# A change to a kernel

A Trainium2 kernel in raw Bass. Each change is traced through the code before it is run; then its result is given, and at the end why.

## The inputs

From the reference program:

~~~python
kernel_name = 'mk_seq_preln_d2_jaxref_r8_1499e8'
~~~

The reference program's inputs, by name, type and shape:

~~~text
L0_attn_hidden_states: float32 [4, 1024, 128]
L0_attn_wq: float32 [128, 128]
L0_attn_bq: float32 [128]
L0_attn_wk: float32 [128, 128]
L0_attn_bk: float32 [128]
L0_attn_wv: float32 [128, 128]
L0_attn_bv: float32 [128]
L0_attn_wo: float32 [128, 128]
L0_attn_bo: float32 [128]
L0_attn_wfq: float32 [128, 128]
L0_attn_bfq: float32 [128]
L0_attn_wfg: float32 [128, 128]
L0_attn_bfg: float32 [128]
L0_attn_up: float32 [16, 1, 8]
L0_attn_uz: float32 [16, 1, 8]
L0_ffn_gate_w: float32 [64, 128]
L0_ffn_gate_b: float32 [64]
L0_ffn_w1: float32 [64, 88, 128]
L0_ffn_w2: float32 [64, 128, 88]
L0_ffn_w3: float32 [64, 88, 128]
L0_ffn_ws1: float32 [176, 128]
L0_ffn_ws2: float32 [128, 176]
L0_ffn_ws3: float32 [176, 128]
L1_attn_ln1_g: float32 [128]
L1_attn_ln1_b: float32 [128]
L1_attn_wq: float32 [128, 128]
L1_attn_wk: float32 [128, 128]
L1_attn_wv: float32 [128, 128]
L1_attn_wo: float32 [128, 128]
L1_attn_bo: float32 [128]
L1_attn_ln2_g: float32 [128]
L1_attn_ln2_b: float32 [128]
L1_attn_w_ff1: float32 [128, 512]
L1_attn_b_ff1: float32 [512]
L1_attn_w_ff2: float32 [512, 128]
L1_attn_b_ff2: float32 [128]
L1_attn_w_d: float32 [128, 128]
L1_attn_b_d: float32 [128]
L1_ffn_router_w: float32 [8, 128]
L1_ffn_gate_w: float32 [8, 128, 256]
L1_ffn_gate_b: float32 [8, 256]
L1_ffn_up_w: float32 [8, 128, 256]
L1_ffn_up_b: float32 [8, 256]
L1_ffn_down_w: float32 [8, 256, 128]
L1_ffn_down_b: float32 [8, 128]
~~~

## The kernel

This version passes the check below. Parts that the changes do not touch are left out, as marked.

~~~python
from contextlib import ExitStack
import concourse.bass as bass
from concourse import mybir
F32 = mybir.dt.float32
F32R = mybir.dt.float32r
BF16 = mybir.dt.bfloat16
I32 = mybir.dt.int32
U32 = mybir.dt.uint32
ALU = mybir.AluOpType
ACT = mybir.ActivationFunctionType
X_AXIS = mybir.AxisListType.X
P = 128
D = 128
B, S = 4, 1024
NT = B * S // P
TB = S // P
H0, DH0 = 16, 8
GH = 4
NG = H0 // GH
R = 32
EPS = 1e-5
START = 1
def stand_alone(eng):
    eng.nop(nofuse=True)
class Steps:
    def __init__(self, eng, sem, base=0, alone=False):
        self.eng, self.sem, self.base, self.alone, self.n = eng, sem, base, alone, 0
# ... lines 28 to 37 left out
def project_batches(nc, t, sem, ps):
    ctx = ExitStack()
    with ctx:
        def sb(name, shape, dt=F32):
            return ctx.enter_context(nc.sbuf_tensor(name, shape, dt))
# ... lines 43 to 48 left out
        stats = sb("stats", [P, TB, 6])
        mv = sb("mv", [P, TB, 2])
# ... lines 51 to 62 left out
        X, qkv, gco = t["X"], t["qkv"], t["gco"]
        loaded, own, rst, trd, act, pe = (sem(n) for n in (
# ... lines 65 to 96 left out
        def _(dve):
            dve.wait_ge(loaded, N_LOADED)
# ... lines 99 to 102 left out
            with dve.Fori(0, B) as b:
# ... lines 104 to 119 left out
                for i in range(TB):
                    dve.wait_ge(tok, b * TB + i + 1)
                    dve.tensor_tensor(qkv[:, b * TB + i, :], ps[4 + i % 2][:, 0:3 * D], biases[:],
                                      ALU.add).then_inc(evac, 1)
# ... lines 124 to 136 left out
        def _(a):
            a.wait_ge(loaded, N_LOADED)
            with a.Fori(0, B) as b:
# ... lines 140 to 142 left out
                for c in range(2):
                    a.wait_ge(pe, b * PE_STEPS + 2)
                    s.done(a.activation(qT[:, c * 512:(c + 1) * 512], ps[2 + c][:], ACT.Identity,
                                        bias=cols[:, 0:1]))
                a.wait_ge(pe, b * PE_STEPS + 4)
                a.wait_ge(own, 3 + b * DVE_STEPS + TB + 5)
                for c in range(2):
                    s.done(a.activation(cT[:, c * 512:(c + 1) * 512], ps[2 + c][:], ACT.Tanh,
                                        bias=cbias[:, 1:2]))
# ... lines 152 to 156 left out
        def _(e):
            e.wait_ge(loaded, N_LOADED)
# ... lines 159 to 185 left out
                e.wait_ge(evac, b * TB + TB)
def attend(nc, t, sem, ps):
    ctx = ExitStack()
    with ctx:
        def sb(name, shape, dt=F32):
            return ctx.enter_context(nc.sbuf_tensor(name, shape, dt))
        STEPS = 16
# ... lines 193 to 199 stand in the diff
        vaug = [sb(f"vaug{i}", [P, TB, GH, R]) for i in range(NG)]
        qT = [sb(f"aqT{i}", [P, S], F32R) for i in range(NG)]
        kT = [sb(f"akT{i}", [P, GH, S], F32R) for i in range(NG)]
        probs = sb("probs", [P, 4, 2, QH])
        mx, rowmax = sb("mx", [P, TB, GH, 2]), sb("rowmax", [P, TB, GH])
        mrow = sb("mrow", [P, TB, GH, R], F32R)
        scaled = sb("scaled", [P, TB, R])
        kconst = sb("kconst", [P, TB, 8])
        ctxT = [sb(f"ctxT{i}", [P, QH]) for i in range(2)]
        zeros = sb("zeros", [P, 512])
        qscale = sb("qscale", [P, TB])
        rden = sb("rden", [P, 2, 4, GH])
        qkv, gco, att = t["qkv"], t["gco"], t["att"]
# ... lines 213 to 221 stand in the diff
        def maxima(at, u):
            return [(at + (2 * j + c) * 0.225, "X", u, (j // TB, j % TB, c))
                    for j in range(GH * TB) for c in range(2)]\
                + halves(at + 14.8, "M", u)
        FIRST = sorted(halves(0, "Q", 0) + halves(0, "K", 0) + maxima(0.1, 0) + halves(5.2, "Q", 1)
                       + halves(7.4, "K", 1), key=lambda x: x[0])
        def batch_events(last):
            out = []
            for g in range(NG):
                k = g * STEPS
                if not (last and g + 1 == NG):
                    out += maxima(k + 0.1, g + 1)
                if not (last and g + 2 >= NG):
                    out += halves(k + 5.2, "Q", g + 2) + halves(k + 7.4, "K", g + 2)
# ... lines 236 to 240 left out
        NF, NE = len(FIRST), len(batch_events(False))
        NFD, NED = by_dve(FIRST), by_dve(batch_events(False))
        assert NE % NB == 0
        class Events:
# ... lines 245 to 250 left out
            def bank(self, n):
                return tp[(n + (NF if self.follows else 0)) % NB]
# ... lines 253 to 255 left out
        def _(sp):
            for counter in (tp_full, pv_done, tp_free, p_ready, half_copied, qk_copied):
                sp.sem_inc(counter, START)
            sp.dma_start(kconst[:], t["kconst"]).then_inc(ld, 16)
            sp.wait_ge(init, INIT)
            rows = t["ybuf"].rearrange("(p n) d -> p (n d)", p=P)
            n = rows.shape[1] // zeros.shape[1]
            for i in range(n):
                sp.dma_start(rows[:, bass.ts(i, zeros.shape[1])], zeros[:]).then_inc(zeroed, 16)
            sp.wait_ge(zeroed, 16 * n)
        POOL_STEPS = 14
        M_STEPS = 3
# ... lines 268 to 282 stand in the diff
            for v in vaug:
                s.done(pool.memset(v[:, :, :, DH0:DH0 + 1], 1.0))
            s.settle()
            assert s.n == POOL_FIRST
            def build(b, u):
                g = u % NG
                unit = b * NG + u
                s = Steps(pool, pool_own, POOL_FIRST + unit * POOL_STEPS, alone=True)
                tiles = bass.ds((b + u // NG) * TB, TB)
# ... lines 292 to 296 left out
                if u == 1:
                    pool.wait_ge(qk_copied, START + 4)
                if u >= 2:
                    pool.wait_ge(dve_own, M_STEPS * (unit - 1))
                    pool.wait_ge(pv_done, START + (b * NG + max(u - NG + 1, 0)) * STEPS)
# ... lines 302 to 329 left out
        def _(e):
            def turned(b, kind, u, c):
                return START + (b * NG + u) * 4 + (2 if kind == "K" else 0) + c + 1
            def event(b, ev, n):
                _, kind, u, at = ev.events[n]
                bank = ev.bank(n)
                if n < NB:
                    if ev.follows:
                        e.wait_ge(tp_free, ev.emptied(0))
                        e.wait_ge(qk_copied, START + (b * NG + 2) * 4)
                elif ev.events[n - NB][1] in "QK":
                    e.wait_ge(qk_copied, turned(b, *ev.events[n - NB][1:]))
                else:
                    e.wait_ge(tp_free, ev.emptied(n - NB + 1))
                if kind == "C":
                    e.wait_ge(half_copied, START + b * 2 * NG + u + 1)
# ... lines 346 to 348 left out
                elif kind == "X":
                    h, i, c = at
                    if (h, i, c) == (0, 0, 0):
                        e.wait_ge(qk_copied, START + (b * NG + u + 1) * 4)
                    last = e.matmul(bank[:], qT[u % NG][:, i * P:(i + 1) * P],
                                    kT[u % NG][:, h, c * 512:(c + 1) * 512], start=True, stop=True)
                else:
                    if kind == "M":
                        e.wait_ge(dve_own, (b * NG + u + 1) * M_STEPS)
                    else:
                        e.wait_ge(pool_own, POOL_FIRST + (b * NG + u + 1) * POOL_STEPS)
# ... lines 360 to 364 left out
                last.then_inc(tp_full, 1)
# ... lines 366 to 375 left out
            def values_step(b, k):
                g, hf, kt = k // STEPS, k // 8 % 2, k % 8
                e.wait_ge(p_ready, START + b * 2 * BS + 2 * k + 2)
                if kt == 0:
                    e.wait_ge(half_copied, START + b * 2 * NG + 2 * g + hf)
# ... lines 381 to 385 left out
            def batch(b, last):
# ... lines 387 to 392 left out
                for k in range(BS + 1):
                    if k < BS:
                        if k % STEPS == 0:
                            m = [x[1:3] for x in ev.events].index(("M", k // STEPS)) + 2 if k else 0
                            e.wait_ge(tp_free, ev.emptied(m))
# ... lines 398 to 405 left out
            first = Events(FIRST)
# ... lines 407 to 412 left out
        def _(a):
            def operands(b, ev, n):
                _, kind, u, c = ev.events[n]
                bank, half = ev.bank(n), slice(c * 512, (c + 1) * 512)
                a.wait_ge(tp_full, START + ev.passed(n) + 1)
# ... lines 418 to 423 left out
                last.then_inc(qk_copied, 1)
            def context(b, u):
                a.wait_ge(pv_done, START + b * BS + 8 * (u + 1))
                a.activation(ctxT[u % 2][:], ctxp[:], ACT.Copy).then_inc(half_copied, 1)
            def batch(b, last):
                ev = Events(batch_events(last), b)
                turns = [n for n, x in enumerate(ev.events) if x[1] in "QK"]
                for n in range(2 * BS):
                    a.wait_ge(s_ready, b * 2 * BS + n + 1)
                    if n % 2 == 0:
                        a.wait_ge(pv_done, START + b * BS + max(n // 2 - 1, 0))
                    a.activation(probs[:, n % 4, :, :], scores[:, n % 2, :, :], ACT.Exp)\
                        .then_inc(p_ready, 1)
                    while turns and n % 2 and ev.events[turns[0]][0] < n // 2 + 1:
                        operands(b, ev, turns.pop(0))
# ... lines 439 to 449 stand in the diff
        @block.vector
# ... lines 451 to 456 stand in the diff
                bank = ev.bank(n)
                if kind in "QK":
                    return
                if kind == "M":
                    if at == 0:
                        dve.wait_ge(tp_free, ev.emptied(n))
                        s = Steps(dve, dve_own, (b * NG + u) * M_STEPS)
                        s.do(dve.tensor_tensor(rowmax[:], mx[:, :, :, 0], mx[:, :, :, 1], ALU.max))
                        s.do(dve.tensor_copy(mrow[:, :, :, 30], rowmax[:]))
                        s.do(dve.tensor_tensor(mrow[:, :, :, 31], rowmax[:], f32(mrow[:, :, :, 30]),
                                               ALU.subtract))
                        assert s.n == M_STEPS
                dve.wait_ge(tp_full, START + ev.passed(n) + 1)
                if kind == "C":
                    v = bank[:].rearrange("p (i h r) -> p i h r", i=4, h=GH)
                    dve.reciprocal(rden[:, u % 2], v[:, :, :, DH0]).then_inc(dve_c, 1)
                    dve.wait_ge(dve_c, b * 2 * NG + u + 1)
# ... lines 474 to 476 left out
                    dve.tensor_tensor(o, v[:, :, :, 0:DH0],
                                      rden[:, u % 2].unsqueeze(3).broadcast_to([P, 4, GH, DH0]),
                                      ALU.mult).then_inc(tp_free, 1)
                elif kind == "X":
                    h, i, c = at
                    dve.reduce_max(mx[:, i, h, c:c + 1], bank[:], X_AXIS).then_inc(tp_free, 1)
                else:
                    q = qT[u % NG][:, at * 512:(at + 1) * 512]
                    dve.tensor_tensor(q, f32(q), bank[:], ALU.add).then_inc(tp_free, 1)
# ... lines 486 to 489 left out
            first = Events(FIRST)
            for n in range(NF):
                event(0, first, n)
            with dve.Fori(0, B - 1) as b:
                batch(b, False)
            batch(B - 1, True)
CH = 4
NC = NT // CH
E0, K0, CAP, I0 = 64, 6, 64, 88
# ... lines 499 to 504 stand in the diff
    s.do(dve.tensor_tensor(tmp[:, 1, :], stats[:, :, 2], stats[:, :, 5], ALU.add))
    s.done(dve.tensor_scalar(mv[:, 0, :], mv[:, 0, :], 0.5, None, ALU.mult))
    s.done(dve.tensor_scalar(tmp[:, 1, :], tmp[:, 1, :], 1.0 / D, EPS, ALU.mult, ALU.add))
    s.do(dve.scalar_tensor_tensor(out=tmp[:, 0, :], in0=tmp[:, 0, :], scalar=0.25, in1=tmp[:, 0, :],
                                  op0=ALU.mult, op1=ALU.mult))
    s.do(dve.tensor_tensor(mv[:, 1, :], tmp[:, 0, :], tmp[:, 1, :], ALU.add))
STATS_STEPS = 7
def output_projection(nc, t, sem, ps):
    ctx = ExitStack()
    with ctx:
        def sb(name, shape, dt=F32):
            return ctx.enter_context(nc.sbuf_tensor(name, shape, dt))
# ... lines 517 to 519 left out
        stats, tmp = sb("stats3", [P, NT, 6]), sb("tmp3", [P, 2, NT])
        X, att, mv = t["X"], t["att"], t["mv"]
        loaded, biased, taken, turned, turned_sb, proj, added, own, varr = (sem("p3_" + n) for n in (
# ... lines 523 to 526 left out
        def _(sp):
            for counter in (turned, added):
                sp.sem_inc(counter, START)
            sp.dma_start(wo[:], t["wo"]).then_inc(loaded, 16)
            sp.dma_start(bo[:], t["bo"].partition_broadcast(P)).then_inc(loaded, 16)
        @block.gpsimd
        def _(pool):
            pool.wait_ge(loaded, 32)
            with pool.Fori(0, NC) as c:
                pool.tensor_tensor(X[:, bass.ds(c * CH, CH), :], X[:, bass.ds(c * CH, CH), :],
                                   bo[:].unsqueeze(1).broadcast_to([P, CH, D]), ALU.add).then_inc(biased, 1)
            pool.wait_ge(own, STATS_STEPS)
            pool.tensor_tensor(mv[:, 1, :], mv[:, 1, :], t["neg_half"][:, 0:NT], ALU.pow).then_inc(varr, 1)
            pool.wait_ge(varr, 1)
        @block.scalar
        def _(a):
            with a.Fori(0, NC // 2) as c2:
                for i in range(2):
                    c = 2 * c2 + i
                    a.wait_ge(turned, START + c)
                    a.activation(ctile[:, i, :, :], att[:, bass.ds(c * CH, CH), :], ACT.Copy).then_inc(taken, 1)
                    a.wait_ge(turned, START + c + 1)
                    a.activation(cT[:, i, :], ps[i][:], ACT.Copy).then_inc(turned_sb, 1)
        @block.tensor
        def _(e):
            e.wait_ge(loaded, 32)
            with e.Fori(0, NC // 2) as c2:
                for i in range(2):
# ... lines 555 to 557 left out
                        last = e.transpose(ps[i][:, k * P:(k + 1) * P], ctile[:, i, k, :], t["ident"][:])
                    last.then_inc(turned, 1)
                    e.wait_ge(turned_sb, c + 1)
                    e.wait_ge(added, START + c)
# ... lines 562 to 566 left out
        def _(dve):
            with dve.Fori(0, NC // 2) as c2:
                for i in range(2):
# ... lines 570 to 572 left out
                    xc = X[:, bass.ds(c * CH, CH), :]
                    dve.tensor_tensor(xc, xc, ps[2 + i][:].rearrange("p (k d) -> p k d", k=CH),
                                      ALU.add).then_inc(added, 1)
                    dve.wait_ge(added, START + c + 1)
                    for k in range(CH):
                        dve.bn_stats(stats[:, c * CH + k, :], X[:, c * CH + k, :]).then_inc(t["stat_sem"], 1)
            dve.wait_ge(t["stat_sem"], NT)
            finish_stats(dve, Steps(dve, own), stats, mv, tmp, NT)
def gate_and_shared(nc, t, sem, ps):
    ctx = ExitStack()
    with ctx:
        def sb(name, shape, dt=F32):
            return ctx.enter_context(nc.sbuf_tensor(name, shape, dt))
# ... lines 586 to 591 left out
        mx, den = sb("gmx", [P, 2, CH]), sb("gden", [P, 2, CH])
# ... lines 593 to 599 left out
        X, mv, keys = t["X"], t["mv"], t["keys"]
        (loaded, norm, turned, turned_sb, up, sil, hrd, down, gat, ex, own, kt, stored, ysum) = (
            sem("p4_" + n) for n in ("loaded", "x_normed", "turned", "turned_copied", "up_done", "silu_done",
# ... lines 603 to 607 left out
        FIRST = 2
# ... lines 609 to 669 left out
        def _(dve):
# ... lines 671 to 674 left out
            def normalise(c, i):
                for k in range(CH):
                    tile = c * CH + k
                    last = dve.tensor_scalar(xrow[:, i, k, 0:D], X[:, tile, :], mv[:, 0, bass.ds(tile, 1)],
                                             mv[:, 1, bass.ds(tile, 1)], ALU.subtract, ALU.mult)
                last.then_inc(norm, 1)
            with dve.Fori(0, NC // 2) as c2:
                for i in range(2):
# ... lines 683 to 715 left out
                    xc = X[:, bass.ds(c * CH, CH), :]
# ... lines 717 to 721 left out
def pick_slots(nc, t, sem, ps):
    ctx = ExitStack()
    with ctx:
        def sb(name, shape, dt=F32):
            return ctx.enter_context(nc.sbuf_tensor(name, shape, dt))
# ... lines 727 to 729 left out
        first = sb("firstk", [P, CAP])
# ... lines 731 to 734 left out
        own, turned = sem("p5_dve_steps"), sem("p5_turned")
# ... lines 736 to 762 left out
def routed_experts(nc, t, sem, ps):
    ctx = ExitStack()
    with ctx:
        def sb(name, shape, dt=F32):
            return ctx.enter_context(nc.sbuf_tensor(name, shape, dt))
        GT = 4
# ... lines 769 to 781 left out
        dst = sb("dstf", [P, GT])
        wl, ixr, gth, turned, turned_sb, up, sil, hrd, down, own, sct, yrd = (sem("p6_" + n) for n in (
# ... lines 784 to 800 left out
        def _(pool):
# ... lines 802 to 809 left out
            with pool.Fori(0, NGR // 2) as g2:
                for i in range(2):
# ... lines 812 to 814 left out
                    pool.tensor_copy(sidx[i][:], gidx[:, bass.ds(g * GT, GT)]).then_inc(ixr, 1)
# ... lines 816 to 827 left out
        def _(a):
            with a.Fori(0, NGR // 2) as g2:
                for i in range(2):
                    g = 2 * g2 + i
                    a.wait_ge(turned, g + 1)
                    a.activation(xT[:], ps[0][:], ACT.Copy).then_inc(turned_sb, 1)
# ... lines 834 to 836 left out
        def _(e):
            with e.Fori(0, NGR // 2) as g2:
                for i in range(2):
# ... lines 840 to 843 left out
                    last.then_inc(turned, 1)
# ... lines 845 to 890 left out
FF = 4 * D
E1, F1 = 8, 256
KSCALE = DH1 ** -0.25
def rstd_of(pool, t, own, steps, ready):
    pool.wait_ge(own, steps)
    pool.tensor_tensor(t["mv"][:, 1, :], t["mv"][:, 1, :], t["neg_half"][:, 0:NT], ALU.pow).then_inc(ready, 1)
def normalise_chunk(dve, out, src, mv, c):
    for k in range(CH):
        tile = c * CH + k
# ... lines 900 to 927 stand in the diff
            rstd_of(pool, t, own, 2 * STATS_STEPS, var1)
# ... lines 929 to 938 stand in the diff
                    last.then_inc(summed, 1)
                    dve.wait_ge(summed, START + c + 1)
                    xc = X[:, bass.ds(c * CH, CH), :]
                    dve.tensor_tensor(xc, xc, ysum[:], ALU.add).then_inc(added, 1)
                    dve.wait_ge(added, c + 1)
                    for k in range(CH):
                        dve.bn_stats(stats[:, c * CH + k, :], X[:, c * CH + k, :]).then_inc(stat, 1)
            dve.wait_ge(stat, NT)
            finish_stats(dve, Steps(dve, own), stats, mv, tmp, NT)
            dve.wait_ge(var1, 1)
            with dve.Fori(0, NC) as c:
                normalise_chunk(dve, XO[:, bass.ds(c * CH, CH), :], X, mv, c).then_inc(nrm, 1)
                dve.wait_ge(nrm, c + 1)
                for k in range(CH):
                    dve.bn_stats(stats[:, c * CH + k, :], XO[:, c * CH + k, :]).then_inc(stat, 1)
            dve.wait_ge(stat, 2 * NT)
            finish_stats(dve, Steps(dve, own, STATS_STEPS), stats, mv, tmp, NT)
def linear_attention(nc, t, sem, ps):
    ctx = ExitStack()
    with ctx:
        def sb(name, shape, dt=F32):
            return ctx.enter_context(nc.sbuf_tensor(name, shape, dt))
        CB = TB // CH
        wk, wqv, wo, bo = sb("wk1", [P, D]), sb("wqv1", [P, 2 * D]), sb("wo1", [P, D]), sb("bo1", [P, D])
        lncol = sb("ln1col", [P, 2])
        block32 = sb("block32", [P, D])
        h = sb("h1", [P, 2, CH, D])
        hT = sb("h1T", [P, 2, CH * P])
# ... lines 967 to 974 left out
        stats, tmp = sb("stats8", [P, NT, 6]), sb("tmp8", [P, 2, NT])
        XO, mv = t["XO"], t["mv"]
        ld, own, nrm, act, pe, biased, stat, rst, own2 = (sem("p8_" + n) for n in (
            "loaded", "dve_steps", "normed", "act_steps", "pe_steps", "xo_biased", "stats", "rstd_ready",
# ... lines 979 to 982 left out
        def _(sp):
            for dst, n in ((wk[:], "l1_wk"), (wqv[:, 0:D], "l1_wq"), (wqv[:, D:2 * D], "l1_wv"),
                           (wo[:], "l1_wo"), (block32[:], "block32")):
                sp.dma_start(dst, t[n]).then_inc(ld, 16)
            sp.dma_start(bo[:], t["l1_bo"].partition_broadcast(P)).then_inc(ld, 16)
            for i, n in enumerate(("ln1_g", "ln1_b")):
                sp.dma_start(lncol[:, i:i + 1], t[n].rearrange("(p a) -> p a", a=1)).then_inc(ld, 16)
# ... lines 990 to 995 stand in the diff
                xc = XO[:, bass.ds(b * TB, TB), :]
                pool.tensor_tensor(xc, xc, bo[:].unsqueeze(1).broadcast_to([P, TB, D]), ALU.add)\
                    .then_inc(biased, 1)
            rstd_of(pool, t, own2, STATS_STEPS, rst)
            pool.wait_ge(rst, 1)
        @block.tensor
        def _(e):
            e.wait_ge(ld, LOADED)
            with e.Fori(0, B) as b:
                a0, d0 = b * ACT_STEPS, b * DVE_STEPS
                for c in range(CB):
                    e.wait_ge(nrm, b * CB + c + 1)
                    for k in range(CH):
                        last = e.transpose(ps[0][:, k * P:(k + 1) * P], h[:, c, k, :], t["ident"][:])
                    last.then_inc(pe, 1)
                    e.wait_ge(act, a0 + 4 * c + 1)
                    e.matmul(ps[1][:], wk[:], hT[:, c, :], start=True, stop=True).then_inc(pe, 1)
# ... lines 1013 to 1043 left out
        def _(a):
            a.wait_ge(ld, LOADED)
# ... lines 1046 to 1069 left out
        def _(dve):
            dve.wait_ge(ld, LOADED)
            with dve.Fori(0, B) as b:
                a0, p0 = b * ACT_STEPS, b * PE_STEPS
                s = Steps(dve, own, b * DVE_STEPS)
                for c in range(CB):
                    normalise_chunk(dve, h[:, c, :, :], XO, mv, b * CB + c).then_inc(nrm, 1)
# ... lines 1077 to 1110 left out
                for c in range(CB):
                    xc = XO[:, bass.ds(b * TB + c * CH, CH), :]
                    s.done(dve.tensor_tensor(xc, xc, ps[6 + c][:].rearrange("p (k d) -> p k d", k=CH),
                                             ALU.add))
                s.settle()
                for k in range(TB):
                    dve.bn_stats(stats[:, b * TB + k, :], XO[:, b * TB + k, :]).then_inc(stat, 1)
                assert s.n == DVE_STEPS, (s.n, DVE_STEPS)
            dve.wait_ge(stat, NT)
            finish_stats(dve, Steps(dve, own2), stats, mv, tmp, NT)
def feed_forward(nc, t, sem, ps):
    ctx = ExitStack()
    with ctx:
        def sb(name, shape, dt=F32):
            return ctx.enter_context(nc.sbuf_tensor(name, shape, dt))
        NF = FF // P
# ... lines 1127 to 1134 stand in the diff
        X, XO, mv = t["X"], t["XO"], t["mv"]
        ld, nrm, turned, hts, f1, gl, f2, ysum, yturned, yts, d1, xs, stat, own, rst, yb_r, xb_r = (
            sem("p9_" + n) for n in (
                "loaded", "normed", "turned", "turned_copied", "ff1_done", "gelu_done", "ff2_done",
                "y_summed", "y_turned", "y_copied", "wd_done", "x_added", "stats", "dve_steps",
                "rstd_ready", "y_biased", "x_biased"))
        block = ctx.enter_context(nc.Block())
        @block.sync
        def _(sp):
            for counter in (ysum, yts, xs, gl, f2, turned, yturned):
                sp.sem_inc(counter, START)
            for dst, n in ((wf1[:], "w_ff1"), (wd[:], "w_d")):
                sp.dma_start(dst, t[n]).then_inc(ld, 16)
            sp.dma_start(wf2[:], t["w_ff2"].rearrange("(f p) d -> p f d", p=P)).then_inc(ld, 16)
            sp.dma_start(bf1[:], t["b_ff1"]).then_inc(ld, 16)
            sp.dma_start(bf2[:], t["b_ff2"].partition_broadcast(P)).then_inc(ld, 16)
# ... lines 1151 to 1157 stand in the diff
            pool.wait_ge(ld, LOADED)
            with pool.Fori(0, NC // 2) as c2:
                for i in range(2):
                    c = 2 * c2 + i
                    cs = bass.ds(c * CH, CH)
                    pool.wait_ge(ysum, START + c)
                    pool.tensor_tensor(yb[:, i, :, :], XO[:, cs, :],
# ... lines 1165 to 1184 stand in the diff
                    last = e.transpose(ps[6][:, k * P:(k + 1) * P], y[:, k, :], t["ident"][:])
                last.then_inc(yturned, 1)
                e.wait_ge(yts, START + c + 1)
                e.wait_ge(xs, START + c)
                for k in range(CH):
# ... lines 1190 to 1273 stand in the diff
        def sb(name, shape, dt=F32):
            return ctx.enter_context(nc.sbuf_tensor(name, shape, dt))
        NF = F1 // P
        w = t["w7"]
        wdn = w["down7"]
        gate, upw = ([w[n + "_high"], w[n + "_low"]] for n in ("gate7", "up7"))
        rw = sb("rw", [P, E1])
        bg, bu = sb("bg7", [P, E1, NF]), sb("bu7", [P, E1, NF])
        bdn = sb("bdn7", [E1, D])
        xf, xT = sb("xf7", [P, CH, D]), sb("xf7T", [P, CH * P])
        xh, xl = sb("xf7h", [P, 2, CH * P], F32R), sb("xf7l", [P, 2, CH * P], F32R)
        sc, rep, top = sb("sc7", [P, CH, E1]), sb("rep7", [P, CH, E1]), sb("top7", [P, CH, 8])
        prob, mx, pw = sb("prob7", [P, CH, E1]), sb("mx7", [P, CH]), sb("pw7", [P, 2, CH, E1])
        pT = sb("pT7", [E1, CH * P])
# ... lines 1288 to 1290 left out
        X, mv = t["X"], t["mv"]
        ld, nrm, turned, xts, xls, own, ex, rt, pt, ptr, db, ini, gu, sl, hd, dn, ac, st = (
# ... lines 1293 to 1302 left out
        def _(sp):
            for counter in (hd, turned, st, ac, ini, rt):
                sp.sem_inc(counter, START)
            sp.dma_start(rw[:], t["router_wT"]).then_inc(ld, 16)
            for dst, n in ((bg, "gate_b1"), (bu, "up_b1")):
                sp.dma_start(dst[:].rearrange("p e n -> p (e n)"), t[n]).then_inc(ld, 16)
            sp.dma_start(bdn[:], t["down_b1"]).then_inc(ld, 16)
# ... lines 1310 to 1314 left out
            sp.wait_ge(st, START + 16 * NC)
        LOADED = 16 * 4
        @block.tensor
        def _(e):
            e.wait_ge(ld, LOADED)
            def turn(c, i):
                e.wait_ge(nrm, c + 1)
                e.wait_ge(ini, START + c)
                for k in range(CH):
                    last = e.transpose(ps[0][:, k * P:(k + 1) * P], xf[:, k, :], t["ident"][:])
                last.then_inc(turned, 1)
# ... lines 1326 to 1337 left out
            def bias(c, i):
# ... lines 1339 to 1344 left out
            def down(c, x):
                e.wait_ge(hd, START + c * UN + (x + 1) * NF)
# ... lines 1347 to 1352 left out
            def body(c, i, first, last_chunk):
                for x in range(E1):
                    for n in range(NF):
                        u = x * NF + n
                        if u == 0:
                            e.wait_ge(xls, c + 1)
                        e.wait_ge(hd, START + c * UN + max(u - 1, 0))
                        for bank, wt in ((2, gate), (3, upw)):
                            terms = ((0, xh), (0, xl), (1, xh))
                            for j, (part, rows) in enumerate(terms):
                                m = e.matmul(ps[bank + 2 * (u % 2)][:], wt[part][:, x, n * P:(n + 1) * P],
                                             rows[:, i, :], start=(j == 0), stop=(j == len(terms) - 1))
                        m.then_inc(gu, 1)
                        if not last_chunk:
                            if u == 2:
                                turn(c + 1, 1 - i)
                            elif u == 4:
                                router(c + 1, 1 - i)
                            elif u == 14:
                                turn_weights(c + 1, 1 - i)
                            elif u == 15:
                                bias(c + 1, 1 - i)
                    if x:
                        down(c, x - 1)
                    elif not first:
                        down(c - 1, E1 - 1)
                if last_chunk:
                    down(c, E1 - 1)
# ... lines 1381 to 1384 left out
        def _(a):
            a.wait_ge(ld, LOADED)
            def turned_rows(c, i):
                a.wait_ge(turned, START + c + 1)
                a.wait_ge(rt, START + c)
                a.activation(xT[:], ps[0][:], ACT.Copy).then_inc(xts, 1)
                a.activation(xh[:, i, :], ps[0][:], ACT.Copy).then_inc(xts, 1)
# ... lines 1392 to 1394 left out
            def body(c, i, first, last_chunk):
                for u in range(UN):
                    a.wait_ge(gu, c * UN + u + 1)
                    a.wait_ge(hd, START + c * UN + max(u - 1, 0))
                    a.activation(sil[:, u % 2, :], ps[2 + 2 * (u % 2)][:], ACT.Silu,
                                 bias=bg[:, u // NF, u % NF:u % NF + 1]).then_inc(sl, 1)
                    if not last_chunk:
                        if u == 2:
                            turned_rows(c + 1, 1 - i)
                        elif u == 7:
                            exponentials(c + 1)
# ... lines 1406 to 1409 left out
        def _(dve):
# ... lines 1411 to 1413 left out
            def route(c, i, u, first=False):
# ... lines 1415 to 1450 left out
                elif u == 14:
                    dve.wait_ge(pt, c + 1)
                    dve.tensor_copy(pT[:], ps[6][0:E1, :]).then_inc(ptr, 1)
                elif u == 15:
# ... lines 1455 to 1457 left out
                    dve.tensor_tensor(acc[:, i, :, :], X[:, bass.ds(c * CH, CH), :],
                                      ps[0][:].rearrange("p (k d) -> p k d", k=CH),
                                      ALU.add).then_inc(ini, 1)
            def add_expert(c, i, x):
                dve.wait_ge(dn, c * E1 + x + 1)
                for k in range(CH):
# ... lines 1464 to 1467 left out
                    dve.scalar_tensor_tensor(out=acc[:, i, k, :], in0=ps[7][:, k * D:(k + 1) * D],
                                             scalar=pw[:, i, k, x:x + 1], in1=acc[:, i, k, :],
                                             op0=ALU.mult, op1=ALU.add).then_inc(ac, 1)
            def body(c, i, first, last_chunk):
                for x in range(E1):
                    for n in range(NF):
                        u = x * NF + n
                        dve.wait_ge(sl, c * UN + u + 1)
                        dve.scalar_tensor_tensor(out=hid[:, x % 2, n, :], in0=ps[3 + 2 * (u % 2)][:],
                                                 scalar=bu[:, x, n:n + 1], in1=sil[:, u % 2, :],
                                                 op0=ALU.add, op1=ALU.mult).then_inc(hd, 1)
                        if not last_chunk:
                            route(c + 1, 1 - i, u)
                    if x:
                        add_expert(c, i, x - 1)
                    elif not first:
                        add_expert(c - 1, 1 - i, E1 - 1)
                if last_chunk:
                    add_expert(c, i, E1 - 1)
# ... lines 1487 to 1489 left out
def network(nc, t):
    with ExitStack() as ctx:
        def sb(name, shape, dt=F32, c=ctx):
            return c.enter_context(nc.sbuf_tensor(name, shape, dt))
        def sem(name):
            return ctx.enter_context(nc.semaphore(name))
        psum = ctx.enter_context(nc.psum_tensor("psum", [P, 4096], F32))
        ps = [psum[:, i * 512:(i + 1) * 512] for i in range(8)]
# ... lines 1498 to 1500 left out
        ident = sb("ident", [P, P])
        t["X"] = sb("X", [P, NT, D])
        t["mv"] = sb("mv_all", [P, 2, NT])
# ... lines 1504 to 1506 left out
        with nc.Block() as block:
            @block.sync
            def _(sp):
                sp.dma_start(ident[:], t["ident"]).then_inc(consts, 16)
# ... lines 1511 to 1514 left out
        t["ident"] = ident
        with ExitStack() as c:
            t["qkv"] = sb("qkv", [P, NT, 3 * D], F32, c)
            t["att"] = t["qkv"][:, :, 0:D]
            with ExitStack() as c2:
                t["gco"] = sb("gco", [P, NT, 2, H0], F32, c2)
# ... lines 1521 to 1523 left out
        with ExitStack() as c:
            for n, dt in (("slotv", F32), ("tok", F32), ("full", F32), ("gidx", I32)):
                t[n] = sb(n, [P, E0 // 2], dt, c)
            with ExitStack() as c2:
                t["keys"] = sb("keys", [E0, N_TOK], F32, c2)
                gate_and_shared(nc, t, sem, ps)
# ... lines 1530 to 1538 stand in the diff
    u = np.arange(S, dtype=np.float64) - S // 2
    u2_low = np.mod(u * u, 128)
    one = np.ones(S)
    krows = np.stack([u * u - u2_low, u2_low, u * u - u2_low, u2_low, u, u, -one, -one], -1)
    part = np.arange(P)
    return {
        "ident": np.eye(P, dtype=np.float32),
# ... lines 1546 to 1550 left out
def kernel(**inputs):
# ... lines 1552 to 1555 left out
    l0, f0, l1, f1 = ({k[len(p):]: v for k, v in a.items() if k.startswith(p)}
# ... lines 1557 to 1586 left out
~~~

## The check

Each version is built for the chip and then run in the instruction-level simulator with its race detector on. The run must end, and the outputs must be finite and agree with the reference within bounds. A version can fail by a data race, a semaphore race, a deadlock, NaN or inf, wrong values, a read of memory that it has not written, or a refusal by the build. The simulator fills memory that was never written with NaN and refuses most reads of bytes that still belong to an earlier tile.

## Change 1, to the kernel above

~~~diff
--- before.py
+++ after.py
@@ -193,7 +193,7 @@
         BS = NG * STEPS
         QH = S // 2
         SCALE = DH0 ** -0.5
-        INIT = 4 + 2 * NG
+        INIT = NG + 2
         NB = 3
         qrow = sb("qrow", [P, TB, GH, R], F32R)
         krow = sb("krow", [P, TB, GH, R], F32R)
@@ -213,9 +213,9 @@
         scores, ctxp, tp = t["scores"], ps[4], [ps[5], ps[6], ps[7]]
         f32 = lambda ap: ap.bitcast(F32)
         (ld, pool_own, s_ready, p_ready, pv_done, half_copied,
-         tp_full, tp_free, qk_copied, dve_own, dve_c, init, zeroed) = (sem("p2_" + n) for n in (
+         tp_full, tp_free, qk_copied, dve_own, dve_c, init, pool_init, zeroed) = (sem("p2_" + n) for n in (
              "loaded", "pool_steps", "scores_ready", "probs_ready", "pv_done", "half_copied",
-             "tp_full", "tp_free", "operands_copied", "dve_steps", "den_ready", "init_done", "rows_zeroed"))
+             "tp_full", "tp_free", "operands_copied", "dve_steps", "den_ready", "rows_begun", "pool_init", "rows_zeroed"))
         block = ctx.enter_context(nc.Block())
         def halves(at, kind, u):
             return [(at, kind, u, c) for c in range(2)]
@@ -268,15 +268,12 @@
         POOL_FIRST = GH + NG
         @block.gpsimd
         def _(pool):
+            pool.memset(f32(qrow[:]), 0.0).then_inc(pool_init, 1)
+            pool.memset(qscale[:], SCALE).then_inc(pool_init, 1)
             for v in vaug:
-                pool.memset(v[:], 0.0).then_inc(init, 1)
-            pool.memset(f32(qrow[:]), 0.0)
-            pool.memset(f32(mrow[:]), 0.0).then_inc(init, 1)
-            pool.memset(zeros[:], 0.0).then_inc(init, 1)
-            pool.memset(qscale[:], SCALE).then_inc(init, 1)
-            pool.memset(mx[:], 0.0).then_inc(init, 1)
+                pool.memset(v[:], 0.0).then_inc(pool_init, 1)
             pool.wait_ge(ld, 16)
-            pool.wait_ge(init, INIT)
+            pool.wait_ge(pool_init, 2 + NG)
             s = Steps(pool, pool_own)
             for h in range(GH):
                 s.done(pool.tensor_copy(krow[:, :, h, 24:32], kconst[:]))
@@ -439,11 +436,13 @@
                     if n % 2 and n // 2 % 8 == 0 and n > 1:
                         context(b, n // 16 - 1)
                 context(b, 2 * NG - 1)
-            a.wait_ge(init, INIT)
             first = Events(FIRST)
             for n, x in enumerate(FIRST):
                 if x[1] in "QK":
+                    if x[1] == "K":
+                        a.wait_ge(init, x[2] + 1)
                     operands(0, first, n)
+            a.wait_ge(init, INIT)
             with a.Fori(0, B - 1) as b:
                 batch(b, False)
             batch(B - 1, True)
@@ -451,6 +450,8 @@
         def _(dve):
             for k in kT:
                 dve.memset(f32(k[:]), 0.0).then_inc(init, 1)
+            dve.memset(f32(mrow[:]), 0.0).then_inc(init, 1)
+            dve.memset(zeros[:], 0.0).then_inc(init, 1)
             dve.wait_ge(init, INIT)
             def event(b, ev, n):
                 _, kind, u, at = ev.events[n]
@@ -499,6 +500,12 @@
 SI = 2 * I0
 ROW = 2 * D
 N_TOK = B * S
+def chunks(eng, body):
+    body(0, 0, True, False)
+    with eng.Fori(0, NC // 2 - 1) as c2:
+        for i in range(2):
+            body(2 * c2 + 1 + i, (1 + i) % 2, False, False)
+    body(NC - 1, 1, False, True)
 def finish_stats(dve, s, stats, mv, tmp, n):
     s.done(dve.tensor_tensor(mv[:, 0, :], stats[:, :, 1], stats[:, :, 4], ALU.add))
     s.done(dve.tensor_tensor(tmp[:, 0, :], stats[:, :, 1], stats[:, :, 4], ALU.subtract))
@@ -900,28 +907,57 @@
         last = dve.tensor_scalar(out[:, k, :], src[:, tile, :], mv[:, 0, bass.ds(tile, 1)],
                                  mv[:, 1, bass.ds(tile, 1)], ALU.subtract, ALU.mult)
     return last
+def expert_weights(nc, t, sb, sem):
+    NF = F1 // P
+    w = {n: sb(n, [P, E1, F1]) for n in ("gate7", "up7")}
+    for n in ("gate7", "up7"):
+        w[n + "_high"], w[n + "_low"] = sb(n + "h", [P, E1, F1], F32R), sb(n + "l", [P, E1, F1], F32R)
+    w["down7"] = sb("down7", [P, E1, NF, D])
+    w["loaded"], w["split_high"], w["split"] = (sem("w7_" + n) for n in ("loaded", "high_parts", "low_parts"))
+    def load(sp):
+        for dst, n in (("gate7", "gate_w1"), ("up7", "up_w1")):
+            sp.dma_start(w[dst][:], t[n].rearrange("e d f -> d e f")).then_inc(w["loaded"], 16)
+        sp.dma_start(w["down7"][:].rearrange("p e n d -> p (e n) d"),
+                     t["down_w1"].rearrange("e (n p) d -> p (e n) d", p=P)).then_inc(w["loaded"], 16)
+    def split(pool):
+        pool.wait_ge(w["loaded"], 48)
+        for n in ("gate7", "up7"):
+            pool.tensor_copy(w[n + "_high"][:], w[n][:]).then_inc(w["split_high"], 1)
+        pool.wait_ge(w["split_high"], 2)
+        for n in ("gate7", "up7"):
+            pool.tensor_tensor(w[n + "_low"][:], w[n][:], w[n + "_high"][:].bitcast(F32), ALU.subtract)\
+                .then_inc(w["split"], 1)
+        pool.wait_ge(w["split"], 2)
+    w["load"], w["do_split"] = load, split
+    return w
 def combine(nc, t, sem, ps):
     ctx = ExitStack()
     with ctx:
         def sb(name, shape, dt=F32):
             return ctx.enter_context(nc.sbuf_tensor(name, shape, dt))
-        yk = sb("yk", [P, 2, CH, K0 * D])
+        YB = 4
+        yk = sb("yk", [P, YB, CH, K0 * D])
         ysum = sb("ysumt", [P, CH, D])
         stats, tmp = sb("stats7", [P, NT, 6]), sb("tmp7", [P, 2, NT])
         X, XO, mv = t["X"], t["XO"], t["mv"]
-        ld, summed, added, stat, own, var1, nrm = (sem("p7_" + n) for n in (
-            "rows_loaded", "summed", "added", "stats", "dve_steps", "rstd_ready", "normed"))
+        ld = [sem(f"p7_rows_loaded_{i}") for i in range(YB)]
+        summed, added, stat, own, var1, nrm = (sem("p7_" + n) for n in (
+            "summed", "added", "stats", "dve_steps", "rstd_ready", "normed"))
         block = ctx.enter_context(nc.Block())
         y = t["ybuf"].rearrange("(c k p s) d -> c p k (s d)", k=CH, p=P, s=K0)
         @block.sync
         def _(sp):
-            for counter in (summed,):
-                sp.sem_inc(counter, START)
-            with sp.Fori(0, NC // 2) as c2:
-                for i in range(2):
-                    c = 2 * c2 + i
-                    sp.wait_ge(summed, START + c)
-                    sp.dma_start(yk[:, i, :, :], y[c]).then_inc(ld, 16)
+            sp.sem_inc(summed, START)
+            def load(c, i):
+                sp.dma_start(yk[:, i, :, :], y[c]).then_inc(ld[i], 16)
+            for c in range(YB):
+                load(c, c)
+            with sp.Fori(1, NC // YB) as c4:
+                for i in range(YB):
+                    c = YB * c4 + i
+                    sp.wait_ge(summed, START + c - YB + 1)
+                    load(c, i)
+            t["w7"]["load"](sp)
         @block.gpsimd
         def _(pool):
             rstd_of(pool, t, own, STATS_STEPS, var1)
@@ -929,10 +965,10 @@
             pool.wait_ge(var1, 2)
         @block.vector
         def _(dve):
-            with dve.Fori(0, NC // 2) as c2:
-                for i in range(2):
-                    c = 2 * c2 + i
-                    dve.wait_ge(ld, (c + 1) * 16)
+            with dve.Fori(0, NC // YB) as c4:
+                for i in range(YB):
+                    c = YB * c4 + i
+                    dve.wait_ge(ld[i], (c4 + 1) * 16)
                     for k in range(CH):
                         last = dve.reduce_sum(ysum[:, k, :], yk[:, i, k, :].rearrange("p (s d) -> p d s", s=K0),
                                               X_AXIS)
@@ -990,6 +1026,7 @@
         LOADED = 16 * 8
         @block.gpsimd
         def _(pool):
+            t["w7"]["do_split"](pool)
             pool.wait_ge(ld, LOADED)
             with pool.Fori(0, B) as b:
                 pool.wait_ge(nrm, (b + 1) * CB)
@@ -1127,8 +1164,8 @@
         wf1, wf2, wd = sb("wf1", [P, FF]), sb("wf2", [P, NF, D]), sb("wd", [P, D])
         lncol, bf1 = sb("ln2col", [P, 2]), sb("bf1", [P, NF])
         bf2, bd = sb("bf2", [P, D]), sb("bd", [P, D])
-        h, hT = sb("h2", [P, 2, CH, D]), sb("h2T", [P, CH * P])
-        f = sb("f2", [P, NF, CH * P])
+        h, hT = sb("h2", [P, 2, CH, D]), sb("h2T", [P, 2, CH * P])
+        f = sb("f2", [P, 2, NF, CH * P])
         y, yT = sb("y2", [P, CH, D]), sb("y2T", [P, CH * P])
         yb = sb("yb2", [P, 2, CH, D])
         stats, tmp = sb("stats9", [P, NT, 6]), sb("tmp9", [P, 2, NT])
@@ -1151,7 +1188,6 @@
             sp.dma_start(bd[:], t["b_d"].partition_broadcast(P)).then_inc(ld, 16)
             for i, n in enumerate(("ln2_g", "ln2_b")):
                 sp.dma_start(lncol[:, i:i + 1], t[n].rearrange("(p a) -> p a", a=1)).then_inc(ld, 16)
-            t["w7"]["load"](sp)
         LOADED = 16 * 8
         @block.gpsimd
         def _(pool):
@@ -1165,20 +1201,26 @@
                                        bf2[:].unsqueeze(1).broadcast_to([P, CH, D]), ALU.add).then_inc(yb_r, 1)
                     pool.tensor_tensor(X[:, cs, :], X[:, cs, :],
                                        bd[:].unsqueeze(1).broadcast_to([P, CH, D]), ALU.add).then_inc(xb_r, 1)
-            t["w7"]["do_split"](pool)
             rstd_of(pool, t, own, STATS_STEPS, rst)
             pool.wait_ge(rst, 1)
         @block.tensor
         def _(e):
             e.wait_ge(ld, LOADED)
-            def back(c):
+            def turn(c, i):
+                e.wait_ge(nrm, c + 1)
+                for k in range(CH):
+                    last = e.transpose(ps[0][:, k * P:(k + 1) * P], h[:, i, k, :], t["ident"][:])
+                last.then_inc(turned, 1)
+            def back(c, i, between=None):
                 e.wait_ge(gl, START + (c + 1) * NF)
                 e.wait_ge(ysum, START + c)
                 for k in range(CH):
                     for n in range(NF):
-                        last = e.matmul(ps[5][:, k * D:(k + 1) * D], f[:, n, k * P:(k + 1) * P], wf2[:, n, :],
-                                        start=(n == 0), stop=(n == NF - 1))
+                        last = e.matmul(ps[5][:, k * D:(k + 1) * D], f[:, i, n, k * P:(k + 1) * P],
+                                        wf2[:, n, :], start=(n == 0), stop=(n == NF - 1))
                 last.then_inc(f2, 1)
+                if between:
+                    between()
                 e.wait_ge(ysum, START + c + 1)
                 e.wait_ge(yts, START + c)
                 for k in range(CH):
@@ -1190,84 +1232,77 @@
                     last = e.matmul(ps[7][:, k * D:(k + 1) * D], yT[:, k * P:(k + 1) * P], wd[:],
                                     start=True, stop=True)
                 last.then_inc(d1, 1)
-            with e.Fori(0, NC // 2) as c2:
-                for i in range(2):
-                    c = 2 * c2 + i
-                    e.wait_ge(nrm, c + 1)
-                    for k in range(CH):
-                        last = e.transpose(ps[0][:, k * P:(k + 1) * P], h[:, i, k, :], t["ident"][:])
-                    last.then_inc(turned, 1)
-                    e.wait_ge(hts, c + 1)
-                    for n in range(NF):
-                        e.wait_ge(gl, START + c * NF + n)
-                        e.matmul(ps[1 + n][:], wf1[:, n * P:(n + 1) * P], hT[:], start=True,
-                                 stop=True).then_inc(f1, 1)
-                    back(c)
+            def body(c, i, first, last):
+                e.wait_ge(hts, c + 1)
+                for n in range(NF):
+                    if not first:
+                        e.wait_ge(gl, START + (c - 1) * NF + n + 1)
+                    e.matmul(ps[1 + n][:], wf1[:, n * P:(n + 1) * P], hT[:, i, :], start=True,
+                             stop=True).then_inc(f1, 1)
+                following = lambda: None if last else turn(c + 1, 1 - i)
+                if first:
+                    following()
+                else:
+                    back(c - 1, 1 - i, following)
+                if last:
+                    back(c, i)
+            turn(0, 0)
+            chunks(e, body)
         @block.scalar
         def _(a):
             a.wait_ge(ld, LOADED)
-            with a.Fori(0, NC) as c:
+            def turned_rows(c, i):
                 a.wait_ge(turned, START + c + 1)
-                a.activation(hT[:], ps[0][:], ACT.Identity, bias=lncol[:, 1:2],
+                a.activation(hT[:, i, :], ps[0][:], ACT.Identity, bias=lncol[:, 1:2],
                              scale=lncol[:, 0:1]).then_inc(hts, 1)
-                a.wait_ge(f2, START + c)
+            def turned_sums(c):
+                a.wait_ge(yturned, START + c + 1)
+                a.activation(yT[:], ps[6][:], ACT.Copy).then_inc(yts, 1)
+            def body(c, i, first, last):
+                if not first:
+                    a.wait_ge(f2, START + c - 1)
                 for n in range(NF):
                     a.wait_ge(f1, c * NF + n + 1)
-                    a.activation(f[:, n, :], ps[1 + n][:], ACT.Gelu_apprx_tanh,
+                    a.activation(f[:, i, n, :], ps[1 + n][:], ACT.Gelu_apprx_tanh,
                                  bias=bf1[:, n:n + 1]).then_inc(gl, 1)
-                a.wait_ge(yturned, START + c + 1)
-                a.activation(yT[:], ps[6][:], ACT.Copy).then_inc(yts, 1)
+                if not last:
+                    turned_rows(c + 1, 1 - i)
+                if not first:
+                    turned_sums(c - 1)
+                if last:
+                    turned_sums(c)
+            turned_rows(0, 0)
+            chunks(a, body)
         @block.vector
         def _(dve):
-            with dve.Fori(0, NC // 2) as c2:
-                for i in range(2):
-                    c = 2 * c2 + i
-                    dve.wait_ge(turned, START + c)
-                    normalise_chunk(dve, h[:, i, :, :], XO, mv, c).then_inc(nrm, 1)
-                    dve.wait_ge(f2, START + c + 1)
-                    dve.wait_ge(yb_r, c + 1)
-                    dve.wait_ge(yturned, START + c)
-                    dve.tensor_tensor(y[:], ps[5][:].rearrange("p (k d) -> p k d", k=CH), yb[:, i, :, :],
-                                      ALU.add).then_inc(ysum, 1)
-                    dve.wait_ge(d1, c + 1)
-                    dve.wait_ge(xb_r, c + 1)
-                    xc = X[:, bass.ds(c * CH, CH), :]
-                    dve.tensor_tensor(xc, xc, ps[7][:].rearrange("p (k d) -> p k d", k=CH),
-                                      ALU.add).then_inc(xs, 1)
-                    dve.wait_ge(xs, START + c + 1)
-                    for k in range(CH):
-                        dve.bn_stats(stats[:, c * CH + k, :], X[:, c * CH + k, :]).then_inc(stat, 1)
+            def normalise(c, i):
+                dve.wait_ge(turned, START + c - 1)
+                normalise_chunk(dve, h[:, i, :, :], XO, mv, c).then_inc(nrm, 1)
+            def back(c, i):
+                dve.wait_ge(f2, START + c + 1)
+                dve.wait_ge(yb_r, c + 1)
+                dve.wait_ge(yturned, START + c)
+                dve.tensor_tensor(y[:], ps[5][:].rearrange("p (k d) -> p k d", k=CH), yb[:, i, :, :],
+                                  ALU.add).then_inc(ysum, 1)
+                dve.wait_ge(d1, c + 1)
+                dve.wait_ge(xb_r, c + 1)
+                xc = X[:, bass.ds(c * CH, CH), :]
+                dve.tensor_tensor(xc, xc, ps[7][:].rearrange("p (k d) -> p k d", k=CH),
+                                  ALU.add).then_inc(xs, 1)
+                dve.wait_ge(xs, START + c + 1)
+                for k in range(CH):
+                    dve.bn_stats(stats[:, c * CH + k, :], X[:, c * CH + k, :]).then_inc(stat, 1)
+            def body(c, i, first, last):
+                if not last:
+                    normalise(c + 1, 1 - i)
+                if not first:
+                    back(c - 1, 1 - i)
+                if last:
+                    back(c, i)
+            normalise_chunk(dve, h[:, 0, :, :], XO, mv, 0).then_inc(nrm, 1)
+            chunks(dve, body)
             dve.wait_ge(stat, NT)
             finish_stats(dve, Steps(dve, own), stats, mv, tmp, NT)
-def chunks(eng, body):
-    body(0, 0, True, False)
-    with eng.Fori(0, NC // 2 - 1) as c2:
-        for i in range(2):
-            body(2 * c2 + 1 + i, (1 + i) % 2, False, False)
-    body(NC - 1, 1, False, True)
-def expert_weights(nc, t, sb, sem):
-    NF = F1 // P
-    w = {n: sb(n, [P, E1, F1]) for n in ("gate7", "up7")}
-    for n in ("gate7", "up7"):
-        w[n + "_high"], w[n + "_low"] = sb(n + "h", [P, E1, F1], F32R), sb(n + "l", [P, E1, F1], F32R)
-    w["down7"] = sb("down7", [P, E1, NF, D])
-    w["loaded"], w["split_high"], w["split"] = (sem("w7_" + n) for n in ("loaded", "high_parts", "low_parts"))
-    def load(sp):
-        for dst, n in (("gate7", "gate_w1"), ("up7", "up_w1")):
-            sp.dma_start(w[dst][:], t[n].rearrange("e d f -> d e f")).then_inc(w["loaded"], 16)
-        sp.dma_start(w["down7"][:].rearrange("p e n d -> p (e n) d"),
-                     t["down_w1"].rearrange("e (n p) d -> p (e n) d", p=P)).then_inc(w["loaded"], 16)
-    def split(pool):
-        pool.wait_ge(w["loaded"], 48)
-        for n in ("gate7", "up7"):
-            pool.tensor_copy(w[n + "_high"][:], w[n][:]).then_inc(w["split_high"], 1)
-        pool.wait_ge(w["split_high"], 2)
-        for n in ("gate7", "up7"):
-            pool.tensor_tensor(w[n + "_low"][:], w[n][:], w[n + "_high"][:].bitcast(F32), ALU.subtract)\
-                .then_inc(w["split"], 1)
-        pool.wait_ge(w["split"], 2)
-    w["load"], w["do_split"] = load, split
-    return w
 def experts_of_two(nc, t, sem, ps):
     ctx = ExitStack()
     with ctx:
@@ -1530,9 +1565,9 @@
                 pick_slots(nc, t, sem, ps)
             routed_experts(nc, t, sem, ps)
         t["XO"] = sb("XO", [P, NT, D])
+        t["w7"] = expert_weights(nc, t, sb, sem)
         combine(nc, t, sem, ps)
         linear_attention(nc, t, sem, ps)
-        t["w7"] = expert_weights(nc, t, sb, sem)
         feed_forward(nc, t, sem, ps)
         experts_of_two(nc, t, sem, ps)
 def constants(np):
~~~

### Trace

1. Hunks in order.
- INIT becomes NG + 2 = 6.
- attend gains a 14th semaphore, `pool_init`.
- Pool's set-up now covers qrow, qscale and vaug only, counted on `pool_init`. The mx memset is gone.
- ACT waits `init` per unit before K operands, and INIT after FIRST.
- DVE takes the memsets of mrow and zeros.
- `chunks` moves up.
- `expert_weights` moves up; combine gets YB = 4, a four-slot yk, a list of four `ld` semaphores and the w7 load.
- linear_attention's Pool runs `do_split`.
- feed_forward: hT and f get two slots, the load and split leave, and PE, ACT and DVE are software-pipelined.
- network allocates w7 before combine.

2. Set-up counts. DVE increments `init` four times for kT, once for mrow and once for zeros, 6 in all. The sync engine, ACT and DVE wait for 6. Pool increments `pool_init` 1 + 1 + 4 = 6 and waits `2 + NG` = 6. Each semaphore has one incrementing engine. The unpacking has 14 targets and 14 names.

3. Can ACT write kT before its memset ends? In FIRST, K of unit 0 waits `init` >= 1 and K of unit 1 waits >= 2. The memsets run `for k in kT` on DVE, whose queue is strict FIFO by the Trainium skill's PSUM page (Engine vs sequencer instructions). Value u + 1 therefore means kT[u] is done. Units 2 and 3 come after `a.wait_ge(init, INIT)`. Q operands write qT, which has no memset. PE reads kT only after `qk_copied`, which follows ACT's wait.

4. Is mx read unwritten? `mx[:, i, h, c:c + 1]` is written by reduce_max for j in 0..31 (h = j // 8, i = j % 8) and c in 0..1, which is all 64 columns. The M event comes after them, and at its first half waits `tp_free` at `ev.emptied(n)` before reading mx. `emptied` is left out, but its use there is unchanged. The memset was redundant.

5. mrow, zeros and qscale. mrow columns 30 and 31 are rewritten by DVE after its own wait for 6, and PE reads mrow after `dve_own`. zeros is read by the sync engine's DMA after `init` 6. In the printed lines qscale is touched only by Pool's memset, and Pool waits for 6 on `pool_init`. vaug's column memset also follows that wait, which covers the full vaug memsets before it.

6. combine's ring, NC = 8. Chunks 0..3 go to slots 0..3 unguarded, with no earlier reader in this block. `Fori(1, 2)` makes one trip with c = 4..7. For c = 4 the wait is summed >= START + 1 = 2. DVE's chunk 0 raises summed from 1 to 2 with the last of four in-order reduce_sums, so slot 0 has been read. For c = 7 the wait is START + 4, chunk 3 summed. DVE waits ld[i] >= 16 at c4 = 0 and 32 at c4 = 1.

7. Can increments mix on ld[i]? The DMA page warns about two in-flight DMAs sharing a semaphore. Here the second load on ld[0] is issued only after summed 2, which follows DVE's passing ld[0] >= 16, so one DMA is in flight per semaphore. The sync engine's `sem_inc(summed, START)` precedes the DMA whose completion DVE awaits, so it is ordered before DVE's first increment.

8. w7 across blocks. The three DMAs are issued in combine and give 48. Pool in linear_attention waits `w["loaded"]` >= 48, reads gate7 and up7, waits split_high 2, writes the low parts and waits split 2. w7 is allocated in network's own stack, so its bytes survive the end of combine's block and no phase tensor shares them. Sharing one semaphore among three DMAs is sound because only the full 48 is awaited. The high, low and down parts are next read in experts_of_two, two blocks later, after Pool saw both counts.

9. Can the split stall linear_attention? It depends only on the DMAs already issued. Pool then continues to `ld` and `nrm`. No increment that the split awaits comes from another engine of that block, so no cycle forms.

10. Space. w7 is gate and up 16 KiB, their parts 32 KiB, down 8 KiB, 56 KiB in all. X and XO make 32 KiB. yk is 4 × 4 × 768 × 4 = 48 KiB, and ysum, stats and tmp make about 3 KiB. The visible total is near 140 KiB of about 208. linear_attention's total cannot be formed because lines 967-974 are left out; with w7, X and XO it starts at 88 KiB. feed_forward grows 10 KiB, to a sum far from the limit.

11. feed_forward PE, first trips. turn(0,0) needs nrm 1. body(0) waits hts 1, fills ps[1..4], then turn(1,1) overwrites ps[0], which hts 1 shows ACT has read. body(1) waits hts 2 and gl >= START + n + 1 before each ps[1 + n], so chunk 0's gelu of that bank is done. back(0,0) waits gl START + 4, reads f slot 0, raises f2, then turn(2,0) writes ps[0], freed by hts 2. Chunks 1..6 come from three loop trips with slots 1,0,1,0,1,0; chunk 7 uses slot 1. At the end, back(6,0) and back(7,1) run; `following` gives None there.

12. Two-slot reuse. ACT writing f[c % 2] needs back(c-2) finished: f2 = START + c - 1, exactly the wait (c = 2 waits START + 1; c = 7 waits START + 6). hT slot 0 for chunk 2 is written after f1 reached 8, while chunk 0's matmuls ended at f1 4. DVE writing h[c % 2] waits turned START + c - 1: for c = 2 that is START + 1, turn(0) done.

13. Do the tail buffers still hold? ps[5] is guarded by ysum START + c, ps[6] by yts START + c, ps[7] by xs START + c. y is guarded by yturned START + c in DVE. ACT overwrites yT after yturned START + c + 1, a PE transpose behind chunk c-1's wd matmuls, and the TensorE page states that matmuls complete in program order. yb slot c is rewritten by Pool after ysum START + c, when chunk c-2 has been consumed.

14. Is there a cycle? In body(1) DVE gives nrm 3 before back(0). PE raises f2 and turned for chunk 2 before waiting ysum START + 1. ACT does the gelus, then turned_rows(2), which needs that turn, then turned_sums(0). PE gets yts, raises d1, and DVE proceeds. At chunk 7 ACT runs turned_sums(6) and turned_sums(7), matching PE's two backs. Pool's yb for chunk 0 needs only START. No cycle appears.

15. Can `turned` >= START + 0 (DVE, chunk 1) be met by PE's increment instead of the sync engine's? PE increments only after `ld` reached LOADED, and those DMAs were issued after the `sem_inc` calls. The order holds, and likewise for f2 and gl.

16. Removed waits. The old `turned` START + c wait and the `f2` wait are replaced by the forms in step 12. The old per-n gl wait also let a matmul follow the previous gelu; that served no buffer.

17. Weighing. No fault was found. The riskiest new access is the gelu write to f's reused slot, closed by `a.wait_ge(f2, START + c - 1)`; next is yk's refill, closed by `sp.wait_ge(summed, START + c - YB + 1)`. The remaining risk is linear_attention's unseen space. The forecast is a pass.

Verdict before the run: it passes the check (chance of passing: 91 in 100).

### Result

The version passed the check.

## Why change 1 passed

A near version failed with a semaphore race:

~~~text
SemaphoreRace: DVE (I-9270) waits for semaphore $166 p7_rows_loaded >= 16, which can be met by SP (I-9227) (incremented it to 16) and also by SP (I-9230) (incremented it to 64): on hardware the wait may pass after either.
~~~

From that version to this one:

~~~diff
--- before.py
+++ after.py
@@ -442,7 +442,6 @@
                     if x[1] == "K":
                         a.wait_ge(init, x[2] + 1)
-                    if n == NF - 1:
-                        a.wait_ge(init, INIT)
                     operands(0, first, n)
+            a.wait_ge(init, INIT)
             with a.Fori(0, B - 1) as b:
                 batch(b, False)
@@ -942,6 +941,7 @@
         stats, tmp = sb("stats7", [P, NT, 6]), sb("tmp7", [P, 2, NT])
         X, XO, mv = t["X"], t["XO"], t["mv"]
-        ld, summed, added, stat, own, var1, nrm = (sem("p7_" + n) for n in (
-            "rows_loaded", "summed", "added", "stats", "dve_steps", "rstd_ready", "normed"))
+        ld = [sem(f"p7_rows_loaded_{i}") for i in range(YB)]
+        summed, added, stat, own, var1, nrm = (sem("p7_" + n) for n in (
+            "summed", "added", "stats", "dve_steps", "rstd_ready", "normed"))
         block = ctx.enter_context(nc.Block())
         y = t["ybuf"].rearrange("(c k p s) d -> c p k (s d)", k=CH, p=P, s=K0)
@@ -950,5 +950,5 @@
             sp.sem_inc(summed, START)
             def load(c, i):
-                sp.dma_start(yk[:, i, :, :], y[c]).then_inc(ld, 16)
+                sp.dma_start(yk[:, i, :, :], y[c]).then_inc(ld[i], 16)
             for c in range(YB):
                 load(c, c)
@@ -969,5 +969,5 @@
                 for i in range(YB):
                     c = YB * c4 + i
-                    dve.wait_ge(ld, (c + 1) * 16)
+                    dve.wait_ge(ld[i], (c4 + 1) * 16)
                     for k in range(CH):
                         last = dve.reduce_sum(ysum[:, k, :], yk[:, i, k, :].rearrange("p (s d) -> p d s", s=K0),
~~~

The likeliest break is combine's new four-slot load. `for c in range(YB): load(c, c)` issues four DMAs with no wait between them. By the Trainium skill's DMA page, each DMA's increment of 16 arrives in parts from engines that finish independently, so one semaphore shared by DMAs in flight can reach a threshold before the awaited rows have landed.

The near version shared one: `.then_inc(ld, 16)` against `dve.wait_ge(ld, (c + 1) * 16)`. Its message names the DVE wait for >= 16, which SP (I-9227), raising it to 16, or SP (I-9230), raising it to 64, could meet. Those totals match the first and fourth preload.

Here `ld = [sem(f"p7_rows_loaded_{i}") for i in range(YB)]` gives each slot its own counter, and DVE waits `ld[i]` >= 16, then 32. The second load into slot 0 is issued only after `sp.wait_ge(summed, START + c - YB + 1)`, which is 2 at c = 4. DVE raises `summed` to 2 only after passing `ld[0]` >= 16 and reading the slot. So at most one DMA per counter is in flight, and the same wait protects the slot's bytes. The rule comes from the skill page and the message agrees. The chip's behaviour was not run.

The trace in hindsight. The forecast was right. Steps 6 and 7 decided it: they recounted the ring and found one DMA in flight on each `ld[i]`, which is exactly what the near version lacked.



The pass settles, for the checker, step 10's doubt about linear_attention's space, whose tensors are partly left out, and step 4's reliance on the left-out `emptied` for the removed mx memset. It also agrees with the absence of a cycle in step 14. Step 17 ranked the gelu write to `f` above yk's refill; the near version's run shows a fault at the yk loads, through the shared semaphore.

To carry over. When a change lets a queue issue several loads before the first is consumed, check that each load in flight has its own completion semaphore, or that every wait on a shared one counts all the loads in flight on it, and that a slot's next load is issued only after the reader has passed that slot's previous wait and has finished reading the slot.
